# A change to a kernel

A Trainium2 kernel in raw Bass. Each change is traced through the code before it is run; then its result is given, and at the end why.

## The inputs

The reference program's inputs, by name, type and shape:

~~~text
x: float32 [2, 1024, 256]
ctx_1024: float32 [2, 154, 256]
L0_xattn_Wq: float32 [256, 256]
L0_xattn_b_q: float32 [256]
L0_xattn_Wk: float32 [256, 256]
L0_xattn_b_k: float32 [256]
L0_xattn_Wv: float32 [256, 256]
L0_xattn_b_v: float32 [256]
L0_xattn_Wo: float32 [256, 256]
L0_xattn_b_o: float32 [256]
L0_ffn_fast_b: float32 [16, 16]
L0_ffn_w_fc: float32 [1024, 256]
L0_ffn_w_proj: float32 [256, 1024]
L0_ffn_u: float32 [1024, 16]
L0_ffn_v: float32 [16, 256]
L0_ffn_gate: float32 []
L1_xattn_wq_w: float32 [256, 256]
L1_xattn_wk_w: float32 [256, 256]
L1_xattn_wv_w: float32 [256, 256]
L1_xattn_dense_w: float32 [256, 256]
L1_xattn_wq_b: float32 [256]
L1_xattn_wk_b: float32 [256]
L1_xattn_wv_b: float32 [256]
L1_xattn_dense_b: float32 [256]
L1_ffn_w_queries: float32 [256, 256]
L1_ffn_keys: float32 [4, 128, 2, 32]
L1_ffn_down_embed: float32 [4096, 256]
L1_ffn_up_embed: float32 [4096, 256]
L1_ffn_w_gate: float32 [512, 256]
L1_ffn_w_up: float32 [512, 256]
L1_ffn_w_down: float32 [256, 512]
L2_xattn_Wq: float32 [256, 256]
L2_xattn_Wk: float32 [256, 256]
L2_xattn_Wv: float32 [256, 256]
L2_xattn_Wo: float32 [256, 256]
L2_ffn_gate_weight: float32 [8, 256]
L2_ffn_w_gate: float32 [8, 128, 256]
L2_ffn_w_up: float32 [8, 128, 256]
L2_ffn_w_down: float32 [8, 256, 128]
L2_ffn_ws_gate: float32 [256, 256]
L2_ffn_ws_up: float32 [256, 256]
L2_ffn_ws_down: float32 [256, 256]
L3_xattn_Wq: float32 [256, 256]
L3_xattn_bq: float32 [256]
L3_xattn_Wk: float32 [256, 256]
L3_xattn_bk: float32 [256]
L3_xattn_Wv: float32 [256, 256]
L3_xattn_bv: float32 [256]
L3_xattn_Wo: float32 [256, 256]
L3_xattn_bo: float32 [256]
L3_ffn_Wg: float32 [256, 8]
L3_ffn_We: float32 [8, 256, 256]
L3_ffn_be: float32 [8, 256]
~~~

## The kernel

This version passes the check below. Parts that the changes do not touch are left out, as marked.

~~~python
from contextlib import ExitStack
import concourse.bass as bass
import numpy as np
from concourse import mybir
FP, BF, U32 = mybir.dt.float32, mybir.dt.bfloat16, mybir.dt.uint32
ALU, ACT, AX = mybir.AluOpType, mybir.ActivationFunctionType, mybir.AxisListType
P = 128
STOP = None
B, T, D = 2, 1024, 256
S = 154
H, DH = 16, 16
KT = D // P
NCH, CH = 4, 512
TI = CH // P
SR = S - P
SP_ = 160
G4 = 4
EPS = 1e-5
HID0, RANK = 1024, 16
NKEY, TOPK, PH, NEXP1, INTER = 128, 8, 4, 4096, 512
E2, M2 = 8, 10
E3 = 8
U = SP_ // 16
EXT = T + SP_
TOPC = 6
RING, GRP = 16, 4
NG = PH * TOPK // GRP
Q_PARTS, K_PARTS = (0, 0, 0, 1, 1, 1, 2), (0, 1, 2, 0, 1, 2, 0)
NB = len(Q_PARTS)
MROW = NB * DH
SWAP = [lane ^ 1 for lane in range(32)]
MAX_UNITS = [(i, h, min(h + 6, H)) for i in range(TI) for h in range(0, H, 6)]
NU = len(MAX_UNITS)
STEPS = dict(kv=4, attn=(3, 5, 1, 3), ffn1=8, ffn2=((0, 1) * 5, 2))
ATTN_PACK = dict(wq=KT * D, wk=KT * D, wv=KT * D, wo=KT * D, bq=2, bk=2, bv=D, bo=D)
CORR_PACK = ATTN_PACK
# ... lines 37 to 40 left out
CONST_PACK = dict(ident=P, mask8=8, padrow=1, iota8=8, selh=4 * 32, valid=SP_)
LATE_PACK = dict(iota=T, ctxr=KT * B * SP_)
ROPE_PACK = dict(cos=T, sin=T)
def columns(pack):
    at, out = 0, {}
    for name, n in pack.items():
        out[name] = slice(at, at + n)
        at += n
    return out, at
def schedule():
    out = [("kv", 0, 0)] + [("attn", 0, c) for c in range(NCH)]
    out += [("tern", 0, 0)] + [("ffn0", 0, c) for c in range(NCH)]
    out += [("kv", 1, 0), ("attn", 1, 0), ("attn", 1, 1)]
    for c in range(2, NCH):
        out += [("ffn1", 1, c - 2), ("attn", 1, c)]
    out += [("ffn1", 1, NCH - 2), ("ffn1", 1, NCH - 1), ("kv", 2, 0)]
    for c in range(0, NCH, 2):
        out += [("attn", 2, c), ("attn", 2, c + 1), ("ffn2", 2, c), ("ffn2", 2, c + 1)]
# ... lines 59 to 65 left out
def build(nc, io, stop=None):
    phases = schedule()[:stop]
    fronts = [n for n, (kind, _, _) in enumerate(phases) if kind in ("attn", "ffn0", "ffn1", "ffn2", "q3", "ffn3")]
    front_of = {n: f for f, n in enumerate(fronts)}
    def instance(n):
        return sum(p[0] == phases[n][0] for p in phases[:n])
    def next_front(n):
        f = sum(m <= n for m in fronts)
        if f >= len(fronts):
            return None
        m = fronts[f]
        kind, b, _ = phases[n]
        if phases[m][0] == "ffn3" and phases[m - 1][0] == "out3":
            return f if kind == "out3" and b == 1 else None
        return f if n == (fronts[f - 1] if f else 0) else None
    def stack_of(n):
        return n + 1 if n + 1 < len(phases) and phases[n + 1][0] == "attn" else None
    def stacks_before(f):
        return sum(phases[m][0] == "attn" for m in fronts[:f])
    ctx = ExitStack()
    with ctx:
        def sb(name, shape, dt=FP):
            return ctx.enter_context(nc.sbuf_tensor(name, shape, dt))
        def sem(name):
            return ctx.enter_context(nc.semaphore(name))
        x_sb = sb("x_sb", [P, NCH * TI, D])
        xa = sb("xa", [P, TI, D])
        xg = [sb(f"xg{i}", [P, TI, D]) for i in range(3)]
        xt = [sb(f"xt{i}", [P, KT, CH]) for i in range(2)]
        stats = sb("stats", [P, TI, 6])
        mv = sb("mv", [P, TI, 2])
        vare, stdev, rstd = sb("vare", [P, TI]), sb("stdev", [P, TI]), sb("rstd", [P, TI])
        AC, AN = columns(ATTN_PACK)
        CC, CN = columns(CORR_PACK)
# ... lines 100 to 103 left out
        KC, KN = columns(CONST_PACK)
        RN, (LC, LN) = columns(ROPE_PACK)[1], columns(LATE_PACK)
        const = sb("const", [P, KN])
        ctxt = sb("ctxt", [P, KT, B * S])
        wattn = sb("wattn", [P, max(AN, CN)])
        wf = sb("wf", [P, max(4096, F1N, F2N, F3N)])
        bufA = sb("bufA", [P, 8832])
        bufB = sb("bufB", [P, 10240])
        ringb = sb("ring", [P, RING * 2 * D])
        prob = [sb(f"prob{c}", [P, P]) for c in range(NCH)]
        rowid = [sb(f"rowid{c}", [P, P], U32) for c in range(NCH)]
        mt = sb("mt", [H, CH], BF)
        m4 = sb("m4", [P, TI, H])
        bqs = sb("bqs", [P, 2])
        psum = ctx.enter_context(nc.psum_tensor("psum", [P, 8, 512], FP))
        scrq = nc.dram_tensor("scr_queries", (3, D, CH), BF).ap()
        scrk = nc.dram_tensor("scr_keys", (3, D, B * SP_), BF).ap()
        scr1 = nc.dram_tensor("scr_corr", (4, P, T + 16), FP).ap()
        scr2 = nc.dram_tensor("scr_roll", (32, 2 * T), FP).ap()
        scrv = nc.dram_tensor("scr_v", (B, SP_, D), FP).ap()
        def bank(i):
            return psum[:, i, :]
# ... lines 126 to 131 left out
        def w(name, kt=KT, where=wattn, cols=AC):
            return where[:, cols[name]].rearrange("p (k n) -> p k n", k=kt)
        def keys(b):
            at = b * H * SP_ // 2
            return bufB[:, at:at + H * SP_ // 2].bitcast(BF).rearrange("p (h k) -> p h k", h=H)
        VA_AT = H * SP_
        QS_AT = VA_AT + 4 * 512
        QP_AT = QS_AT + H * CH // 2
        queries = bufB[:, QS_AT:QP_AT].bitcast(BF).rearrange("p (h n) -> p h n", h=H)
        qparts = bufB[:, QP_AT:QP_AT + 3 * CH].bitcast(BF).rearrange("p (z g n) -> p z g n", z=3, g=2)
        def vmain(b):
            return bufB[:, VA_AT + b * 512:VA_AT + (b + 1) * 512]
        def vrest(b):
            at = VA_AT + 1024 + b * 512
            return bufB[:, at:at + 512].rearrange("p (g n) -> p g n", g=G4)
        ld_const, ld_x, ld_ctx, ld_rope = sem("ld_const"), sem("ld_x"), sem("ld_ctx"), sem("ld_rope")
        ld_attn = sem("ld_attn")
        ld_f0, ld_f1, ld_f2, ld_f3 = sem("ld_f0"), sem("ld_f1"), sem("ld_f2"), sem("ld_f3")
        ends = {e: sem(f"end_{e}") for e in ("pe", "act", "dve")}
        ld_late = sem("ld_late")
        fr_var, fr_std, fr_xn, fr_tp, fr_ev = (sem(s) for s in ("fr_var", "fr_std", "fr_xn", "fr_tp", "fr_ev"))
        kv_k, kv_kt, kv_v, kv_z, kv_m, kv_p, kv_wr, kv_rd = (
            sem(s) for s in ("kv_k", "kv_kt", "kv_v", "kv_z", "kv_m", "kv_p", "kv_wr", "kv_rd"))
        sk_q, sk_f, sk_p, sk_wr, sk_rd = (sem(s) for s in ("sk_q", "sk_f", "sk_p", "sk_wr", "sk_rd"))
        at_p1, at_mx, at_mt, at_mts, at_mr, at_s2, at_ex, at_pv = (
            sem(s) for s in ("at_p1", "at_mx", "at_mt", "at_mts", "at_mr", "at_s2", "at_ex", "at_pv"))
        at_ou, at_tt, at_on, at_tb, at_ot, at_wo = (
            sem(s) for s in ("at_ou", "at_tt", "at_on", "at_tb", "at_ot", "at_wo"))
        tn_w, tn_z, tn_zs, tn_u, tn_nat, tn_tp, tn_ev = (
            sem(s) for s in ("tn_w", "tn_z", "tn_zs", "tn_u", "tn_nat", "tn_tp", "tn_ev"))
        f0_h, f0_r, f0_sq, f0_y, f0_x = (sem(s) for s in ("f0_h", "f0_r", "f0_sq", "f0_y", "f0_x"))
        f1_q, f1_qt, f1_sim, f1_tk, f1_g, f1_sg, f1_hm, f1_y, f1_x = (
            sem(s) for s in ("f1_q", "f1_qt", "f1_sim", "f1_tk", "f1_g", "f1_sg", "f1_hm", "f1_y", "f1_x"))
        f1_sc, f1_se, f1_idx, f1_dot, f1_ew, f1_acc = (
            sem(s) for s in ("f1_sc", "f1_se", "f1_idx", "f1_dot", "f1_ew", "f1_acc"))
        gathered = [sem(f"gathered{i}") for i in range(RING // GRP)]
        f2_lg, f2_sc, f2_g, f2_sg, f2_hm, f2_y, f2_x = (
            sem(s) for s in ("f2_lg", "f2_sc", "f2_g", "f2_sg", "f2_hm", "f2_y", "f2_x"))
        f3_lg, f3_ls, f3_ex, f3_gt, f3_gp, f3_gs, f3_b, f3_y, f3_x = (
            sem(s) for s in ("f3_lg", "f3_ls", "f3_ex", "f3_gt", "f3_gp", "f3_gs", "f3_b", "f3_y", "f3_x"))
        k3_k, k3_kt, k3_v, k3_vs, k3_wr, k3_rd, k3_st = (
            sem(s) for s in ("k3_k", "k3_kt", "k3_v", "k3_vs", "k3_wr", "k3_rd", "k3_st"))
        q3_q, q3_s = sem("q3_q"), sem("q3_s")
        co_c, co_s, co_wr, co_rd, co_m = (sem(s) for s in ("co_c", "co_s", "co_wr", "co_rd", "co_m"))
        tp_c, tp_n, tp_e, tp_r, tp_wr, tp_rd = (sem(s) for s in ("tp_c", "tp_n", "tp_e", "tp_r", "tp_wr", "tp_rd"))
        o3_o, o3_s, o3_y, o3_x = (sem(s) for s in ("o3_o", "o3_s", "o3_y", "o3_x"))
        own_dve, own_act, own_pool = sem("own_dve"), sem("own_act"), sem("own_pool")
        stored, end_pool = sem("stored"), sem("end_pool")
        block = ctx.enter_context(nc.Block())
        def normed(f):
            kind, _, c = phases[fronts[f]]
            return xg[c % 3] if kind == "ffn1" else xa
        def enter(eng, me, n):
            if n:
                for e, s in ends.items():
                    if e != me:
                        eng.wait_ge(s, n)
        def leave(eng, me):
            eng.drain().then_inc(ends[me], 1)
        class Own:
            def __init__(self, eng, s):
                self.eng, self.s, self.n = eng, s, 0
            def mark(self, ins):
                self.n += 1
                ins.then_inc(self.s, 1)
            def wait(self):
                self.eng.wait_ge(self.s, self.n)
            def link(self, ins):
                self.mark(ins)
                self.wait()
        def A(at, n):
            return bufA[:, at:at + n]
        probs = [A(2560 * i, 2560).rearrange("p (h n) -> p h n", h=5) for i in range(2)]
        oun = A(5120, 2048).rearrange("p (g n) -> p g n", g=G4)
# ... lines 206 to 212 left out
        kparts = A(2048, 3 * B * SP_).bitcast(BF).rearrange("p (z g b s) -> p z g b s", z=3, g=2, b=B)
        rope = sb("rope", [P, max(RN, LN)])
        late = rope
        iota = late[:, LC["iota"]]
        ctxr = late[:, LC["ctxr"]].rearrange("p (k n) -> p k n", k=KT)
        fc_t = wf[:, 0:2048].rearrange("p (k n) -> p k n", k=KT)
        proj_t = wf[:, 2048:4096].rearrange("p (m n) -> p m n", m=8)
        raw0 = ringb[:, 0:F0N]
        fcnat = raw0[:, F0["fc"]].rearrange("p (m n) -> p m n", m=8)
        projnat = raw0[:, F0["proj"]].rearrange("p (o n) -> p o n", o=2)
        TN = 0
        utg = raw0[:, F0["ut"]]
        lowv = A(TN, D)
        absum, hi_th, lo_th, sclip = A(TN + D, 10), A(TN + D + 10, 10), A(TN + D + 20, 10), A(TN + D + 30, 10)
        tplus, tminus = A(TN + D + 64, 1024), A(TN + D + 64 + 1024, 1024)
        hid0r = A(0, 4096).rearrange("p (m n) -> p m n", m=8)
        hid0 = A(4096, 4096).rearrange("p (m n) -> p m n", m=8)
        def f0(name):
            return raw0[:, F0[name]]
        def w1(name, kt=KT):
            return w(name, kt, wf, F1)
        q1 = A(0, 1024).rearrange("p (g n) -> p g n", g=2)
        sg1 = A(1024, 1024).rearrange("p (g n) -> p g n", g=2)
        hm1 = A(2048, 2048).rearrange("p (m n) -> p m n", m=4)
        topv = A(4096, 256).rearrange("p (a r k) -> p a r k", a=2, k=TOPK)
        topi = A(4352, 256).bitcast(U32).rearrange("p (a r k) -> p a r k", a=2, k=TOPK)
        topf = A(4608, 256).rearrange("p (a r k) -> p a r k", a=2, k=TOPK)
        sums = A(4864, 1024).rearrange("p (r i j) -> p r i j", r=16, i=TOPK)
        best = A(6912, 128).rearrange("p (r k) -> p r k", r=16)
        pos = A(0, 128).bitcast(U32)
        pside = [A(128 + 128 * z, 128).bitcast(U32) for z in range(2)]
        psidef = [A(384 + 128 * z, 128) for z in range(2)]
        pick = [A(640 + 128 * z, 128) for z in range(2)]
        rowf = A(896, 128)
        eq = [A(4864 + 1024 * z, 1024).rearrange("p (r k j) -> p r k j", r=16, k=TOPK) for z in range(2)]
        ex1 = A(7040, 128)
        esum, erec = A(7168, 16), A(7184, 16)
        dots, ew, ewu, ewd = (sb(s, [P, 4, GRP]) for s in ("dots", "ew", "ewu", "ewd"))
        ones4, minus4, base4 = (sb(s, [P, GRP]) for s in ("ones4", "minus4", "base4"))
        ring = ringb[:, :].rearrange("p (s n) -> p s n", s=RING)
        def w2(name, kt=KT):
            return w(name, kt, wf, F2)
        sg2 = A(0, 1024).rearrange("p (g n) -> p g n", g=2)
        hm2 = A(1024, 5120).rearrange("p (m n) -> p m n", m=M2)
        sc2 = A(6144, 32)
        tv2 = A(6176, 32).rearrange("p (i k) -> p i k", i=TI)
        ti2 = A(6208, 32).bitcast(U32).rearrange("p (i k) -> p i k", i=TI)
        tf2 = A(6240, 32).rearrange("p (i k) -> p i k", i=TI)
        s2 = [A(6272 + 8 * z, 4) for z in range(4)]
        comb2 = [A(6304 + 32 * z, 32).rearrange("p (i e) -> p i e", i=TI) for z in range(3)]
        def w3(name, kt=KT):
            return w(name, kt, wf, F3)
        ex3 = A(0, 32)
        lg3 = A(32, 32).rearrange("p (i e) -> p i e", i=TI)
        mx3 = A(64, 4)
        tv3 = A(96, 32).rearrange("p (i k) -> p i k", i=TI)
        ti3 = A(128, 32).bitcast(U32).rearrange("p (i k) -> p i k", i=TI)
        tf3 = A(160, 32).rearrange("p (i k) -> p i k", i=TI)
        pr3 = A(192, 32)
        s3 = [A(224 + 8 * z, 4) for z in range(4)]
        comb3 = [A(256 + 32 * z, 32).rearrange("p (i e) -> p i e", i=TI) for z in range(3)]
        gate3 = A(256, 32)
        gatet = A(512, 512)
        k3t = A(0, 2 * B * SP_).rearrange("p (g n) -> p g n", g=2)
        v3m = A(1024, 512).rearrange("p (b n) -> p b n", b=B)
        v3r = A(1536, 512).rearrange("p (b n) -> p b n", b=B)
        v3s = A(2048, 4 * U * 16).rearrange("p (a u d) -> p a u d", a=4, u=U)
        qx = A(0, 2 * EXT).rearrange("p (g n) -> p g n", g=2)
        c1 = [A(2400 + 1040 * g, 1040) for g in range(2)]
        c2 = [A(4480 + 1024 * g, 1024) for g in range(2)]
        cor = A(6528, T)
        rolls = A(0, 4 * (T + SP_))
# ... lines 285 to 288 left out
        def kst(b, g):
            return bufB[:, (2 * b + g) * U * P:(2 * b + g + 1) * U * P].rearrange("p (u n) -> p u n", u=U)
        def vst(b, g):
            at = 4 * U * P + (2 * b + g) * U * P
            return bufB[:, at:at + U * P].rearrange("p (u n) -> p u n", u=U)
        def roll(a):
            return rolls[:, a * (T + SP_):(a + 1) * (T + SP_)]
        @block.tensor
        def _(eng):
            mm = eng.matmul
            def front(f):
                if f is None:
                    return
                eng.wait_ge(fr_xn, TI * (f + 1))
                if f:
                    eng.wait_ge(fr_ev, KT * f)
                if stacks_before(f):
                    eng.wait_ge(sk_p, stacks_before(f))
                for kt in range(KT):
                    for i in range(TI):
                        ins = eng.transpose(psum[:, 6 + kt, i * P:(i + 1) * P], normed(f)[:, i, kt * P:(kt + 1) * P], ident)
                    ins.then_inc(fr_tp, 1)
            def stack(n):
                if n is None:
                    return
                f = front_of[n]
                eng.wait_ge(fr_ev, KT * (f + 1))
                for g in range(2):
                    for kt in range(KT):
                        ins = mm(bank(6 + g), w("wq")[:, kt, g * P:(g + 1) * P], xt[f % 2][:, kt, :], start=kt == 0, stop=kt == KT - 1)
                ins.then_inc(sk_q, 1)
# ... lines 320 to 344 left out
            def attn(n, layer, c):
# ... lines 346 to 349 left out
                for u, (i, h0, h1) in enumerate(MAX_UNITS):
# ... lines 351 to 353 left out
                    for h in range(h0, h1):
                        z, at = (h - h0) // 3, (h - h0) % 3 * S
                        ins = mm(psum[:, pair + z, at:at + S], queries[0:MROW, h, i * P:(i + 1) * P], keys(b)[0:MROW, h, 0:S],
                                 start=True, stop=True)
                    ins.then_inc(at_p1, 1)
# ... lines 359 to 364 left out
                def weigh(G):
                    eng.wait_ge(at_ex, 12 * k + 3 * G + 3)
                    if G:
                        eng.wait_ge(at_ou, 4 * k + G)
                    p = probs[G % 2]
                    mm(bank(5), vrest(b)[:, G, :], p[:, 4, :], start=True, stop=False, skip_group_check=True)
                    for j in range(4):
                        h = 4 * G + j
                        ins = mm(psum[32 * j:32 * j + 32, 5, :], vmain(b)[:, h * 32:h * 32 + 32], p[:, j, :],
                                 start=False, stop=True, skip_group_check=True)
                    ins.then_inc(at_pv, 1)
# ... lines 376 to 436 left out
            def ffn0(n, c):
# ... lines 438 to 448 left out
                for i in range(TI):
# ... lines 450 to 453 left out
                    ins.then_inc(f0_y, 1)
            def ffn1(n, c):
                k, x = instance(n), xt[front_of[n] % 2]
                enter(eng, "pe", n)
# ... lines 458 to 560 left out
            def q3(n, c):
                k, x = instance(n), xt[front_of[n] % 2]
                enter(eng, "pe", n)
                eng.wait_ge(fr_ev, KT * (front_of[n] + 1))
                for g in range(2):
                    for kt in range(KT):
                        ins = mm(bank(g), w("wq", KT, wattn, CC)[:, kt, g * P:(g + 1) * P], x[:, kt, :], start=kt == 0, stop=kt == KT - 1)
                ins.then_inc(q3_q, 1)
                front(next_front(n))
# ... lines 570 to 603 left out
            for n, (kind, layer, c) in enumerate(phases):
                {"kv": lambda: kv(n, layer), "attn": lambda: attn(n, layer, c), "tern": lambda: tern(n),
                 "ffn0": lambda: ffn0(n, c), "ffn1": lambda: ffn1(n, c), "ffn2": lambda: ffn2(n, c), "ffn3": lambda: ffn3(n, c),
                 "kv3": lambda: kv3(n), "q3": lambda: q3(n, c), "corr": lambda: corr(n, layer), "top": lambda: enter(eng, "pe", n),
                 "out3": lambda: out3(n, layer)}[kind]()
                leave(eng, "pe")
        @block.scalar
        def _(eng):
            act = eng.activation
            own = Own(eng, own_act)
            def front(f):
                if f is None:
                    return
                for kt in range(KT):
                    eng.wait_ge(fr_tp, KT * f + kt + 1)
                    act(xt[f % 2][:, kt, :], bank(6 + kt), ACT.Copy).then_inc(fr_ev, 1)
            def stack(n):
                if n is None or phases[n][1] == 2:
                    return
                eng.wait_ge(sk_q, instance(n) + 1)
                for g in range(2):
                    act(qf[:, g, :], bank(6 + g), ACT.Identity, bias=bqs[:, g:g + 1], scale=0.25).then_inc(sk_f, 1)
                    act(qparts[:, 0, g, :], bank(6 + g), ACT.Identity, bias=bqs[:, g:g + 1], scale=0.25).then_inc(sk_f, 1)
            def deviation(f):
                if f is None:
                    return
                eng.wait_ge(fr_var, f + 1)
                act(stdev[:, :], vare[:, :], ACT.Sqrt).then_inc(fr_std, 1)
# ... lines 632 to 650 left out
                def unload(G):
                    eng.wait_ge(at_pv, 4 * k + G + 1)
                    act(oun[:, G, :], bank(5), ACT.Copy).then_inc(at_ou, 1)
# ... lines 654 to 685 left out
            def ffn0(n, c):
                k = instance(n)
                enter(eng, "act", n)
                deviation(next_front(n))
                for m in range(8):
                    eng.wait_ge(f0_h, 8 * k + m + 1)
                    act(hid0r[:, m, :], bank(m % 4), ACT.Relu).then_inc(f0_r, 1)
                front(next_front(n))
            def ffn1(n, c):
                k = instance(n)
                enter(eng, "act", n)
# ... lines 697 to 700 left out
                for m in range(4):
                    eng.wait_ge(f1_g, 4 * k + m + 1)
                    act(sg1[:, m % 2, :], bank(4), ACT.Silu).then_inc(f1_sg, 1)
                eng.wait_ge(f1_sc, k + 1)
                act(ex1[:, :], ex1[:, :], ACT.Exp).then_inc(f1_se, 1)
                front(next_front(n))
                stack(stack_of(n))
# ... lines 708 to 720 left out
            def ffn3(n, c):
                k = instance(n)
                enter(eng, "act", n)
                deviation(next_front(n))
                eng.wait_ge(f3_ls, k + 1)
                act(ex3[:, :], ex3[:, :], ACT.Exp).then_inc(f3_ex, 1)
                eng.wait_ge(f3_gp, k + 1)
                act(gatet[0:E3, :], psum[0:E3, 4, :], ACT.Copy).then_inc(f3_gs, 1)
                front(next_front(n))
            def kv3(n):
                enter(eng, "act", n)
                eng.wait_ge(k3_k, 1)
                for g in range(2):
                    for b in range(B):
                        act(k3t[:, g, b * SP_:b * SP_ + S], psum[:, g, b * S:(b + 1) * S], ACT.Identity,
                            bias=wattn[:, CC["bk"].start + g:CC["bk"].start + g + 1]).then_inc(k3_kt, 1)
                eng.wait_ge(k3_v, 1)
                for b in range(B):
                    act(v3m[:, b, :], psum[:, 2 + b, 0:D], ACT.Copy).then_inc(k3_vs, 1)
                    act(v3r[0:32, b, :], psum[0:32, 2 + b, D:2 * D], ACT.Copy).then_inc(k3_vs, 1)
            def q3(n, c):
                k = instance(n)
                enter(eng, "act", n)
                deviation(next_front(n))
                eng.wait_ge(q3_q, k + 1)
                at = (c % 2) * CH
                for g in range(2):
                    bias = wattn[:, CC["bq"].start + g:CC["bq"].start + g + 1]
                    act(qx[:, g, at:at + CH], bank(g), ACT.Identity, bias=bias)
                    if c % 2 == 0:
                        act(qx[:, g, T:EXT], psum[:, g, 0:SP_], ACT.Identity, bias=bias)
                front(next_front(n))
            def corr(n, b):
                enter(eng, "act", n)
                for g in range(2):
                    eng.wait_ge(co_c, 2 * b + g + 1)
                    act(c1[g][:, 0:T], psum[:, 2 * g:2 * g + 2, :].rearrange("p a n -> p (a n)"), ACT.Copy).then_inc(co_s, 1)
                    act(c1[g][:, T:T + 16], psum[:, 2 * g, 0:16], ACT.Copy).then_inc(co_s, 1)
            def top(n):
                enter(eng, "act", n)
                eng.wait_ge(tp_n, 1)
                act(topw[0:32, 0:8], topw[0:32, 0:8], ACT.Exp).then_inc(tp_e, 1)
            def out3(n, b):
                enter(eng, "act", n)
                deviation(next_front(n))
                for g in range(2):
                    for N in range(2):
                        eng.wait_ge(o3_o, 4 * b + 2 * g + N + 1)
                        act(ot3[:, g, N * 512:(N + 1) * 512], bank(2 * g + N), ACT.Copy).then_inc(o3_s, 1)
                front(next_front(n))
            for n, (kind, layer, c) in enumerate(phases):
                {"kv": lambda: kv(n, layer), "attn": lambda: attn(n, layer, c), "tern": lambda: tern(n),
                 "ffn0": lambda: ffn0(n, c), "ffn1": lambda: ffn1(n, c), "ffn2": lambda: ffn2(n, c), "ffn3": lambda: ffn3(n, c),
                 "kv3": lambda: kv3(n), "q3": lambda: q3(n, c), "corr": lambda: corr(n, layer), "top": lambda: top(n),
                 "out3": lambda: out3(n, layer)}[kind]()
                leave(eng, "act")
        @block.vector
        def _(eng):
            own = Own(eng, own_dve)
            tt, ts, stt = eng.tensor_tensor, eng.tensor_scalar, eng.scalar_tensor_tensor
            def cast(ap, shape):
                return ap.broadcast_to(shape)
            gather = dict(named=0, dotted=0, added=0)
            def accumulate():
                g = gather["added"]
                c, i, base = g // (TI * NG), g // NG % TI, GRP * (g % (RING // GRP))
                x = x_sb[:, c * TI + i, :]
                eng.wait_ge(f1_ew, g + 1)
                if g:
                    eng.wait_ge(f1_acc, g)
                for j in range(GRP):
                    ins = stt(x, ring[:, base + j, D:2 * D], ew[:, g % 4, j:j + 1], x, ALU.mult, ALU.add)
                    if j < GRP - 1:
                        own.link(ins)
                ins.then_inc(f1_acc, 1)
                gather["added"] += 1
            def gather_steps(count):
                for _ in range(count):
                    g = gather["dotted"]
                    if g == gather["named"]:
                        return
                    c, i, base = g // (TI * NG), g // NG % TI, GRP * (g % (RING // GRP))
                    eng.wait_ge(gathered[g % (RING // GRP)], 16 * GRP * (g // (RING // GRP) + 1))
                    for j in range(GRP):
                        row = ring[:, base + j, 0:D]
                        ins = eng.tensor_tensor_reduce(row, xg[c % 3][:, i, :], row, 1.0, 0.0, ALU.mult, ALU.add, dots[:, g % 4, j:j + 1])
                    ins.then_inc(f1_dot, 1)
                    gather["dotted"] += 1
                    if g > gather["added"]:
                        accumulate()
            def gather_all(c):
                if c < 0:
                    return
                gather_steps(max(0, (c + 1) * TI * NG - gather["dotted"]))
                if gather["added"] < (c + 1) * TI * NG:
                    accumulate()
                eng.wait_ge(f1_acc, (c + 1) * TI * NG)
            def front(f):
                if f is None:
                    return
                kind, layer, c = phases[fronts[f]]
                if (kind, layer) == ("attn", 2):
                    gather_all(c)
                if kind == "ffn1":
                    gather_all(c - 3)
                for i in range(TI):
# ... lines 827 to 830 left out
                own.wait()
                ts(vare[:, :], mv[:, :, 1], EPS, None, ALU.add).then_inc(fr_var, 1)
                eng.wait_ge(fr_std, f + 1)
                own.link(eng.reciprocal(rstd[:, :], stdev[:, :]))
                if f:
                    eng.wait_ge(fr_tp, KT * f)
                for i in range(TI):
                    ts(normed(f)[:, i, :], x_sb[:, c * TI + i, :], mv[:, i, 0:1], rstd[:, i:i + 1], ALU.subtract, ALU.mult)\
                        .then_inc(fr_xn, 1)
            def add_x(c, i, src):
                return tt(x_sb[:, c * TI + i, :], x_sb[:, c * TI + i, :], src, ALU.add)
            def split(src, parts):
                own.link(tt(src, src, parts[0], ALU.subtract))
                own.link(eng.tensor_copy(parts[1], src))
                return tt(parts[2], src, parts[1], ALU.subtract)
            def stack(n):
                if n is None:
                    return
                k, (_, layer, c) = instance(n), phases[n]
                if layer == 2:
                    eng.wait_ge(sk_q, k + 1)
                    at = (c % 2) * CH
                    cos, sin = rope[:, at:at + CH], rope[:, T + at:T + at + CH]
                    for g in range(2):
                        own.mark(stt(qf[:, g, :], bank(6 + g), 0.25, cos, ALU.mult, ALU.mult))
                        own.link(eng.stream_shuffle(qsw, bank(6 + g), SWAP))
                        own.link(stt(qsw, qsw, 0.25, sin, ALU.mult, ALU.mult))
                        own.link(tt(qf[:, g, :], qf[:, g, :], qsw, ALU.add))
                    own.link(eng.tensor_copy(qparts[:, 0], qf))
                else:
                    eng.wait_ge(sk_f, 4 * (k + 1))
                split(qf, [qparts[:, z] for z in range(3)]).then_inc(sk_p, 1)
            def kv(n, layer):
# ... lines 864 to 874 left out
                if layer == 2:
# ... lines 876 to 881 left out
                    own.wait()
                    own.link(tt(kts, kts, ksw, ALU.add))
                own.link(eng.tensor_copy(kparts[:, 0], kts))
                split(kts, [kparts[:, z] for z in range(3)]).then_inc(kv_p, 1)
# ... lines 886 to 896 left out
            def attn(n, layer, c):
# ... lines 898 to 914 left out
                for i in range(TI):
                    eng.wait_ge(at_tt, 4 * k + i + 1)
                    sums_and_values = psum[:, i, :].rearrange("p (h n) -> p h n", h=H)
                    own.link(eng.reciprocal(oden[:, i, :], sums_and_values[:, :, DH]))
                    tt(onorm[:, i, :].rearrange("p (h d) -> p h d", h=H), sums_and_values[:, :, 0:DH],
                       cast(oden[:, i, :].unsqueeze(2), [P, H, DH]), ALU.mult).then_inc(at_on, 1)
# ... lines 921 to 925 left out
            def tern(n):
                enter(eng, "dve", n)
                eng.wait_ge(ld_f0, 16)
                ts(utg[0:RANK, :], utg[0:RANK, :], f0("gate")[0:RANK, :], None, ALU.mult).then_inc(tn_w, 1)
                own.mark(eng.tensor_reduce(absum[:, 0:8], fcnat, AX.X, ALU.add, apply_absolute_value=True))
                own.link(eng.tensor_reduce(absum[:, 8:10], projnat, AX.X, ALU.add, apply_absolute_value=True))
                own.mark(ts(sclip[:, 0:8], absum[:, 0:8], 1.0 / D, 1e-5, ALU.mult, ALU.max))
                own.link(ts(sclip[:, 8:10], absum[:, 8:10], 1.0 / HID0, 1e-5, ALU.mult, ALU.max))
                own.mark(ts(hi_th, sclip, 0.5, None, ALU.mult))
                own.link(ts(lo_th, sclip, -0.5, None, ALU.mult))
                for r in range(10):
                    nat, n_ = (fcnat[:, r, :], D) if r < 8 else (projnat[:, r - 8, :], HID0)
                    own.mark(ts(tplus[:, 0:n_], nat, hi_th[:, r:r + 1], sclip[:, r:r + 1], ALU.is_gt, ALU.mult))
                    own.link(ts(tminus[:, 0:n_], nat, lo_th[:, r:r + 1], sclip[:, r:r + 1], ALU.is_lt, ALU.mult))
                    if r < 8:
                        own.link(tt(nat, tplus[:, 0:n_], tminus[:, 0:n_], ALU.subtract))
                        eng.wait_ge(tn_u, r + 1)
                        tt(nat, nat, psum[:, 1 + r % 2, 0:D], ALU.add).then_inc(tn_nat, 1)
                    else:
                        tt(nat, tplus[:, 0:n_], tminus[:, 0:n_], ALU.subtract).then_inc(tn_nat, 1)
                        eng.wait_ge(tn_nat, r + 1)
            def ffn0(n, c):
                k = instance(n)
                enter(eng, "dve", n)
                front(next_front(n))
                for m in range(8):
                    eng.wait_ge(f0_r, 8 * k + m + 1)
                    tt(hid0[:, m, :], hid0r[:, m, :], hid0r[:, m, :], ALU.mult).then_inc(f0_sq, 1)
                for i in range(TI):
                    eng.wait_ge(f0_y, 4 * k + i + 1)
                    add_x(c, i, psum[:, 4 + i % 2, 0:D]).then_inc(f0_x, 1)
            def ffn1(n, c):
# ... lines 958 to 960 left out
                for i in range(TI):
                    eng.wait_ge(f1_sim, 4 * k + i + 1)
                    for p in range(2):
                        for h in range(PH):
                            own.mark(eng.max(topv[:, p, i * PH + h, :], psum[:, 2 * (i % 2) + p, h * NKEY:(h + 1) * NKEY]))
                    own.wait()
                    for p in range(2):
# ... lines 968 to 976 left out
                R = 16
                own.link(tt(sums, cast(topv[:, 0].unsqueeze(3), [P, R, 8, 8]), cast(topv[:, 1].unsqueeze(2), [P, R, 8, 8]), ALU.add))
                for r in range(R):
                    own.mark(eng.max(best[:, r, :], sums[:, r].rearrange("p i j -> p (i j)")))
                own.wait()
                ex = ex1.rearrange("p (r k) -> p r k", r=R)
                tt(ex, best, cast(best[:, :, 0:1], [P, R, 8]), ALU.subtract).then_inc(f1_sc, 1)
                for r in range(R):
                    own.mark(eng.max_index(pos[:, r * 8:r * 8 + 8], best[:, r, :], sums[:, r].rearrange("p i j -> p (i j)")))
                own.wait()
                own.mark(ts(pside[0], pos, 3, None, ALU.logical_shift_right))
                own.link(ts(pside[1], pos, 7, None, ALU.bitwise_and))
                for z in range(2):
                    own.mark(eng.tensor_copy(psidef[z], pside[z]))
# ... lines 991 to 1000 left out
                own.wait()
                own.link(stt(rowf, pick[0], float(NKEY), pick[1], ALU.mult, ALU.add))
                ts(rowid[c][:, :], rowf, float(NEXP1 - 1), None, ALU.min).then_inc(f1_idx, 1)
                eng.wait_ge(f1_se, k + 1)
                own.link(eng.reduce_sum(esum, ex, AX.X))
                own.link(eng.reciprocal(erec, esum))
                tt(prob[c][:, :].rearrange("p (r k) -> p r k", r=R), ex, cast(erec.unsqueeze(2), [P, R, 8]), ALU.mult).then_inc(f1_idx, 1)
                for i in range(TI):
                    eng.wait_ge(f1_y, 4 * k + i + 1)
                    own.mark(add_x(c, i, psum[:, i, 0:D]))
                own.wait()
                stack(stack_of(n))
                gather["named"] += TI * NG
                gather_steps(STEPS["ffn1"])
            def ffn2(n, c):
                k = instance(n)
# ... lines 1017 to 1019 left out
                best_two(sc2, tv2, ti2, tf2)
                own.link(tt(s2[0], tv2[:, :, 0], tv2[:, :, 1], ALU.add))
                own.link(ts(s2[1], s2[0], 1e-20, None, ALU.add))
                own.link(eng.reciprocal(s2[2], s2[1]))
                own.link(ts(s2[3], s2[2], 2.5, None, ALU.mult))
                spread(comb2, tv2, tf2, s2[3])
                for m in range(M2):
# ... lines 1027 to 1030 left out
                for y in range(TI * 9):
# ... lines 1032 to 1036 left out
                    ins = add_x(c, i, src) if e == 8 else stt(
                        x_sb[:, c * TI + i, :], src, comb2[0][:, i, e:e + 1], x_sb[:, c * TI + i, :], ALU.mult, ALU.add)
                    ins.then_inc(f2_x, 1)
                    if e == 8:
                        gather_steps(STEPS["ffn2"][1])
            def best_two(src, tv, ti, tf):
                for i in range(TI):
                    own.mark(eng.max(tv[:, i, :], src[:, i * 8:(i + 1) * 8]))
                own.wait()
                for i in range(TI):
                    own.mark(eng.max_index(ti[:, i, :], tv[:, i, :], src[:, i * 8:(i + 1) * 8]))
                own.wait()
                own.link(eng.tensor_copy(tf, ti))
            def spread(comb, tv, tf, scale):
                shape = [P, TI, 8]
                for r in range(2):
                    own.mark(tt(comb[r], cast(tf[:, :, r:r + 1], shape), cast(iota8.unsqueeze(1), shape), ALU.is_equal))
                own.wait()
                for r in range(2):
                    own.mark(tt(comb[r], comb[r], cast(tv[:, :, r:r + 1], shape), ALU.mult))
                own.wait()
                own.link(tt(comb[2], comb[0], comb[1], ALU.add))
                own.link(tt(comb[0], comb[2], cast(scale.unsqueeze(2), shape), ALU.mult))
            def ffn3(n, c):
# ... lines 1061 to 1070 left out
                own.link(eng.reduce_sum(s3[0], ex, AX.X))
                own.link(eng.reciprocal(s3[1], s3[0]))
                own.link(tt(pr3.rearrange("p (i e) -> p i e", i=TI), ex, cast(s3[1].unsqueeze(2), shape), ALU.mult))
                best_two(pr3, tv3, ti3, tf3)
                own.link(tt(s3[2], tv3[:, :, 0], tv3[:, :, 1], ALU.add))
                own.link(eng.reciprocal(s3[3], s3[2]))
                spread(comb3, tv3, tf3, s3[3])
                eng.sem_inc(f3_gt, 1)
                for y in range(TI * 4):
# ... lines 1080 to 1083 left out
                    for r in range(2):
                        e = 2 * (y % 4) + r
                        ins = stt(x_sb[:, c * TI + i, :], psum[:, y % 4, r * D:(r + 1) * D], comb3[0][:, i, e:e + 1],
                                  x_sb[:, c * TI + i, :], ALU.mult, ALU.add)
                        if r == 0:
                            own.link(ins)
# ... lines 1090 to 1111 left out
            def top(n):
# ... lines 1113 to 1115 left out
                own.link(eng.tensor_copy(cor[r, :], psum[r, 4:6, :].rearrange("p a n -> p (a n)")))
                own.link(eng.max(topm[r, :], cor[r, :]))
                own.mark(eng.max_index(topj[r, :], topm[r, :], cor[r, :]))
                tt(topw[r, :], topm[r, :], cast(topm[r, 0:1], [32, 8]), ALU.subtract).then_inc(tp_n, 1)
                own.wait()
                own.link(eng.tensor_copy(topjf[r, :], topj[r, :]))
                own.link(ts(topjf[r, :], topjf[r, :], -1.0, float(T), ALU.mult, ALU.add))
                own.link(ts(topm[r, :], topjf[r, :], float(T), float(T), ALU.is_ge, ALU.mult))
                own.link(tt(topjf[r, :], topjf[r, :], topm[r, :], ALU.subtract))
                eng.wait_ge(tp_e, 1)
                own.link(eng.reduce_sum(rsum3[r, 0:1], topw[r, 0:TOPC], AX.X))
                own.link(eng.reciprocal(rsum3[r, 1:2], rsum3[r, 0:1]))
                own.link(ts(topw[r, :], topw[r, :], rsum3[r, 1:2], None, ALU.mult))
                for k in range(TOPC):
                    out = rollw if k == 0 else rollt[k % 2]
                    own.link(ts(out[r, :], iota[r, :], topjf[r, k:k + 1], topw[r, k:k + 1], ALU.is_equal, ALU.mult))
                    if k:
                        own.link(tt(rollw[r, :], rollw[r, :], out[r, :], ALU.add))
                eng.sem_inc(tp_r, 1)
            def out3(n, b):
                enter(eng, "dve", n)
                front(next_front(n))
                for i in range(8):
                    eng.wait_ge(o3_y, 8 * b + i + 1)
                    add_x(2 * b, i, psum[:, 4 + i % 2, 0:D]).then_inc(o3_x, 1)
            def q3(n):
                enter(eng, "dve", n)
                front(next_front(n))
            for n, (kind, layer, c) in enumerate(phases):
                {"kv": lambda: kv(n, layer), "attn": lambda: attn(n, layer, c), "tern": lambda: tern(n),
                 "ffn0": lambda: ffn0(n, c), "ffn1": lambda: ffn1(n, c), "ffn2": lambda: ffn2(n, c), "ffn3": lambda: ffn3(n, c),
                 "kv3": lambda: kv3(n), "q3": lambda: q3(n), "corr": lambda: enter(eng, "dve", n), "top": lambda: top(n),
                 "out3": lambda: out3(n, layer)}[kind]()
                leave(eng, "dve")
        @block.gpsimd
        def _(eng):
            own = Own(eng, own_pool)
            for b in range(B):
                own.mark(eng.memset(vmain(b).rearrange("p (h n) -> p h n", h=H)[:, :, DH:32], 1.0))
                own.mark(eng.memset(vrest(b), 0.0))
            own.mark(eng.memset(ones4[:, :], 1.0))
            own.mark(eng.memset(minus4[:, :], -1.0))
            own.mark(eng.memset(base4[:, :], float(np.exp(-1.0))))
            own.wait()
            for b in range(B):
                for j in range(4):
                    ins = eng.memset(vrest(b)[32 * j:32 * j + SR, :, j * 32 + DH:j * 32 + 32], 1.0)
            ins.then_inc(kv_z, 1)
            def fetch(g):
                c, s, at = g // (TI * NG), g % (RING // GRP), g % (TI * NG) * GRP
                if at == 0:
                    eng.wait_ge(f1_idx, 2 * (c + 1))
                if g >= RING // GRP:
                    eng.wait_ge(f1_acc, g - RING // GRP + 1)
                for j in range(GRP):
                    eng.indirect_dma_start(ring[:, s * GRP + j, :], None, io["table"],
                                           bass.IndirectOffsetOnAxis(ap=rowid[c][:, at + j:at + j + 1], axis=0))\
                        .then_inc(gathered[s], 16)
            def weights(g):
                c, s, at = g // (TI * NG), g % 4, g % (TI * NG) * GRP
                op = eng.tensor_tensor
                eng.wait_ge(f1_dot, g + 1)
                if g >= 4:
                    eng.wait_ge(f1_acc, g - 3)
                own.mark(op(ewd[:, s, :], base4[:, :], dots[:, s, :], ALU.pow))
                own.link(op(ewu[:, s, :], dots[:, s, :], prob[c][:, at:at + GRP], ALU.mult))
                own.link(op(ewd[:, s, :], ewd[:, s, :], ones4[:, :], ALU.add))
                own.link(op(ewd[:, s, :], ewd[:, s, :], minus4[:, :], ALU.pow))
                op(ew[:, s, :], ewu[:, s, :], ewd[:, s, :], ALU.mult).then_inc(f1_ew, 1)
            groups, behind = sum(p[0] == "ffn1" for p in phases) * TI * NG, RING // GRP - 1
            for g in range(groups + behind):
                if g < groups:
                    fetch(g)
                if behind <= g < groups + behind and groups:
                    weights(g - behind)
            eng.drain().then_inc(end_pool, 1)
        @block.sync
        def _(eng):
            loads = {}
            def load(dst, src, s):
                loads[s.name] = (s, loads.get(s.name, (s, 0))[1] + 16)
                eng.dma_start(dst, src).then_inc(s, 16)
            def last(kind, layer):
                ns = [n for n, p in enumerate(phases) if p[0] == kind and p[1] == layer]
                return max(ns) if ns else None
            def after(n):
                for s in ends.values():
                    eng.wait_ge(s, n + 1)
            def stack(n):
                if n is None:
                    return
                k = instance(n)
                eng.wait_ge(sk_p, k + 1)
                eng.dma_start(scrq.rearrange("z (g p) n -> p (z g) n", p=P),
                              qparts.rearrange("p z g n -> p (z g) n")).then_inc(sk_wr, 16)
                eng.wait_ge(sk_wr, 16 * (k + 1))
                if k:
                    eng.wait_ge(at_s2, 12 * k)
                for z in range(NB):
                    eng.dma_start(queries[z * DH:(z + 1) * DH], scrq[Q_PARTS[z]].rearrange("(h d) n -> d h n", d=DH))\
                        .then_inc(sk_rd, 16)
            load(x_sb[:, :, :], io["x"].rearrange("(i p) d -> p i d", p=P), ld_x)
            load(const[:, :], io["const"], ld_const)
            load(ctxt[:, :, :].rearrange("p k n -> p (k n)"), io["ctxt"], ld_ctx)
            load(wattn[:, 0:AN], io["attn0"], ld_attn)
            load(raw0, io["ffn0"], ld_f0)
            load(rope[:, :], io["rope"], ld_rope)
            for n, (kind, layer, c) in enumerate(phases):
                if kind == "kv":
                    enter(eng, "sp", n)
# ... lines 1226 to 1261 left out
                if kind == "top":
# ... lines 1263 to 1266 left out
                    for a in range(4):
                        src = bass.AP(scr2.tensor, 8 * a * 2 * T + T - SP_ - 15, [[2 * T, 8], [1, 16], [1, T + SP_]])
                        eng.dma_start(roll(a), src).then_inc(tp_rd, 16)
                if kind == "ffn3" or (stop is not None and n == len(phases) - 1):
                    eng.wait_ge(ends["dve"], n + 1)
                    for q in ([c] if kind == "ffn3" else range(NCH)):
                        eng.dma_start(io["out"].rearrange("(i p) d -> p i d", p=P)[:, q * TI:(q + 1) * TI, :],
                                      x_sb[:, q * TI:(q + 1) * TI, :]).then_inc(stored, 16)
                if kind == "attn" and n == last("attn", layer):
                    after(n)
                    if layer < 2:
# ... lines 1278 to 1282 left out
                if n == last("ffn0", 0):
                    after(n)
                    load(wf[:, 0:F1N], io["ffn1"], ld_f1)
                if n == last("ffn1", 1):
                    after(n)
                    load(wf[:, 0:F2N], io["ffn2"], ld_f2)
# ... lines 1289 to 1295 left out
def packed(widths, **arrays):
    cols, n = columns(widths)
    out = np.zeros((P, n), np.float32)
    for name, a in arrays.items():
        a = np.asarray(a, np.float32).reshape(a.shape[0], -1)
        out[:a.shape[0], cols[name]] = a
    return out
def by_rows(w):
    w = np.asarray(w)
    return w.reshape(-1, P, w.shape[1]).transpose(1, 0, 2)
def per_feature(b):
    return np.asarray(b).reshape(2, P).T
def on_all(row):
    return np.broadcast_to(np.asarray(row).reshape(1, -1), (P, np.size(row)))
# ... lines 1310 to 1327 left out
def kernel(**inputs):
# ... lines 1329 to 1332 left out
    def attention(wq, wk, wv, wo, bq, bk, bv, bo):
        return packed(ATTN_PACK, wq=by_rows(wq), wk=by_rows(wk), wv=by_rows(wv), wo=by_rows(wo), bq=per_feature(bq),
                      bk=per_feature(bk), bv=on_all(bv), bo=on_all(bo))
# ... lines 1336 to 1353 left out
    for h in range(PH):
        keys[:, h, :, h, :] = f1["keys"][h].transpose(1, 2, 0)
    arrays["ffn1"] = packed(FFN1_PACK, wq=by_rows(f1["w_queries"].T), keys=keys.reshape(2, P, 512).transpose(1, 0, 2),
                            wg=by_rows(f1["w_gate"].T), wu=by_rows(f1["w_up"].T), wd=by_rows(f1["w_down"].T))
    arrays["table"] = np.concatenate([f1["down_embed"], f1["up_embed"]], axis=1)
# ... lines 1359 to 1366 left out
    for name, v in arrays.items():
        ins[f"in_{name}"] = np.ascontiguousarray(v)
        io[name] = nc.dram_tensor(f"in_{name}", v.shape, FP, kind="ExternalInput").ap()
    io["out"] = nc.dram_tensor("out", (B * T, D), FP, kind="ExternalOutput").ap()
# ... lines 1371 to 1374 left out
~~~

## The check

Each version is built for the chip and then run in the instruction-level simulator with its race detector on. The run must end, and the outputs must be finite and agree with the reference within bounds. A version can fail by a data race, a semaphore race, a deadlock, NaN or inf, wrong values, a read of memory that it has not written, or a refusal by the build. The simulator fills memory that was never written with NaN and refuses most reads of bytes that still belong to an earlier tile.

## Change 1, to the kernel above

~~~diff
--- before.py
+++ after.py
@@ -162,8 +162,8 @@
         f0_h, f0_r, f0_sq, f0_y, f0_x = (sem(s) for s in ("f0_h", "f0_r", "f0_sq", "f0_y", "f0_x"))
         f1_q, f1_qt, f1_sim, f1_tk, f1_g, f1_sg, f1_hm, f1_y, f1_x = (
             sem(s) for s in ("f1_q", "f1_qt", "f1_sim", "f1_tk", "f1_g", "f1_sg", "f1_hm", "f1_y", "f1_x"))
-        f1_sc, f1_se, f1_idx, f1_dot, f1_ew, f1_acc = (
-            sem(s) for s in ("f1_sc", "f1_se", "f1_idx", "f1_dot", "f1_ew", "f1_acc"))
+        f1_sc, f1_se, f1_idx, f1_dot, f1_ex, f1_acc = (
+            sem(s) for s in ("f1_sc", "f1_se", "f1_idx", "f1_dot", "f1_ex", "f1_acc"))
         gathered = [sem(f"gathered{i}") for i in range(RING // GRP)]
         f2_lg, f2_sc, f2_g, f2_sg, f2_hm, f2_y, f2_x = (
             sem(s) for s in ("f2_lg", "f2_sc", "f2_g", "f2_sg", "f2_hm", "f2_y", "f2_x"))
@@ -247,8 +247,8 @@
         eq = [A(4864 + 1024 * z, 1024).rearrange("p (r k j) -> p r k j", r=16, k=TOPK) for z in range(2)]
         ex1 = A(7040, 128)
         esum, erec = A(7168, 16), A(7184, 16)
-        dots, ew, ewu, ewd = (sb(s, [P, 4, GRP]) for s in ("dots", "ew", "ewu", "ewd"))
-        ones4, minus4, base4 = (sb(s, [P, GRP]) for s in ("ones4", "minus4", "base4"))
+        dots, edot, wdot, ew = (sb(s, [P, 4, GRP]) for s in ("dots", "edot", "wdot", "ew"))
+        base4 = sb("base4", [P, GRP])
         ring = ringb[:, :].rearrange("p (s n) -> p s n", s=RING)
         def w2(name, kt=KT):
             return w(name, kt, wf, F2)
@@ -785,7 +785,12 @@
                 g = gather["added"]
                 c, i, base = g // (TI * NG), g // NG % TI, GRP * (g % (RING // GRP))
                 x = x_sb[:, c * TI + i, :]
-                eng.wait_ge(f1_ew, g + 1)
+                s, at = g % 4, g % (TI * NG) * GRP
+                eng.wait_ge(f1_ex, g + 1)
+                own.mark(tt(wdot[:, s, :], dots[:, s, :], prob[c][:, at:at + GRP], ALU.mult))
+                own.link(ts(edot[:, s, :], edot[:, s, :], 1.0, None, ALU.add))
+                own.link(eng.reciprocal(edot[:, s, :], edot[:, s, :]))
+                own.link(tt(ew[:, s, :], wdot[:, s, :], edot[:, s, :], ALU.mult))
                 if g:
                     eng.wait_ge(f1_acc, g)
                 for j in range(GRP):
@@ -1153,8 +1158,6 @@
             for b in range(B):
                 own.mark(eng.memset(vmain(b).rearrange("p (h n) -> p h n", h=H)[:, :, DH:32], 1.0))
                 own.mark(eng.memset(vrest(b), 0.0))
-            own.mark(eng.memset(ones4[:, :], 1.0))
-            own.mark(eng.memset(minus4[:, :], -1.0))
             own.mark(eng.memset(base4[:, :], float(np.exp(-1.0))))
             own.wait()
             for b in range(B):
@@ -1171,23 +1174,16 @@
                     eng.indirect_dma_start(ring[:, s * GRP + j, :], None, io["table"],
                                            bass.IndirectOffsetOnAxis(ap=rowid[c][:, at + j:at + j + 1], axis=0))\
                         .then_inc(gathered[s], 16)
-            def weights(g):
-                c, s, at = g // (TI * NG), g % 4, g % (TI * NG) * GRP
-                op = eng.tensor_tensor
+            def exponential(g):
                 eng.wait_ge(f1_dot, g + 1)
-                if g >= 4:
-                    eng.wait_ge(f1_acc, g - 3)
-                own.mark(op(ewd[:, s, :], base4[:, :], dots[:, s, :], ALU.pow))
-                own.link(op(ewu[:, s, :], dots[:, s, :], prob[c][:, at:at + GRP], ALU.mult))
-                own.link(op(ewd[:, s, :], ewd[:, s, :], ones4[:, :], ALU.add))
-                own.link(op(ewd[:, s, :], ewd[:, s, :], minus4[:, :], ALU.pow))
-                op(ew[:, s, :], ewu[:, s, :], ewd[:, s, :], ALU.mult).then_inc(f1_ew, 1)
-            groups, behind = sum(p[0] == "ffn1" for p in phases) * TI * NG, RING // GRP - 1
-            for g in range(groups + behind):
-                if g < groups:
-                    fetch(g)
-                if behind <= g < groups + behind and groups:
-                    weights(g - behind)
+                eng.tensor_tensor(edot[:, g % 4, :], base4[:, :], dots[:, g % 4, :], ALU.pow).then_inc(f1_ex, 1)
+            groups = sum(p[0] == "ffn1" for p in phases) * TI * NG
+            for g in range(groups):
+                fetch(g)
+                if g >= 2:
+                    exponential(g - 2)
+            for g in range(max(0, groups - 2), groups):
+                exponential(g)
             eng.drain().then_inc(end_pool, 1)
         @block.sync
         def _(eng):
~~~

### Trace

1. The hunks, in order.
 - Semaphores: `f1_ew` goes and `f1_ex` comes.
 - Buffers: `ewu`, `ewd`, `ones4`, `minus4` go; `edot`, `wdot` come; `dots`, `ew`, `base4` keep their shapes.
 - Vector `accumulate`: waits `f1_ex`, then computes `wdot`, `edot`+1, its reciprocal and `ew` on slot `g % 4`.
 - Pool prologue: two memsets go.
 - Pool body: `weights` becomes `exponential`, without `f1_acc` wait or own links, and the lag drops from 3 groups to 2, with a two-group tail.

2. Names, space and legality. Each of the four `[P, 4, GRP]` tiles takes 64 bytes per partition, as before, and two 16-byte tiles go, so SBUF shrinks. In the printed lines `f1_ew`, `ones4`, `minus4`, `ewu` and `ewd` are used only where the diff removes them. `prob`, `ts`, `tt` and `own` are in scope of `accumulate`. `s` and `at` are locals there. All new operands are fp32 in SBUF, starting at partition 0, and `reciprocal`, `tensor_scalar` with `None` and `tensor_tensor` on Vector are forms already used. Pool keeps `tensor_tensor` with `ALU.pow` on SBUF operands, as the old first line did. Nothing here for the build to refuse.

3. Arithmetic. `edot` = exp(-1)^dot = exp(-dot). Vector forms 1+exp(-dot), inverts it, and multiplies by dot*prob. The old code did the same with `pow` to -1. Indices: g=0 gives c=0, at=0; g=37 gives c=1, s=1, at=20; g=127 gives c=3, s=3, at=124, and 124+4=128 is the width of `prob[c]`. The result is the same weight.

4. Is `base4` ready? Its memset is marked as the fifth Pool mark (two per b for two b, plus one), and `own.wait()` waits for 5. Every `exponential` follows.

5. Read of `edot` by Vector. `accumulate` waits `f1_ex >= g+1`. The increment sits on the `pow` instruction itself, so completion covers the write. Could `exponential(g+1)` supply the count for g? Both increments come from Pool instructions in program order. The Trainium skill describes the Pool queue as strict FIFO per core, and an instruction as complete only when all eight cores have finished. An instruction's count needs its slowest core, and every core does g before g+1, so g cannot complete after g+1. Counts arrive in order.

6. Overwrite of `edot`: the wait `f1_acc >= g-3` is gone. Is anything left for slot reuse? `exponential(4)` writes slot 0, which `accumulate(0)` read and rewrote. Pool runs fetch(6) first, waiting `f1_acc >= 3`, so accumulates 0, 1, 2 are done. Middle: exponential(60) follows fetch(62), with `f1_acc >= 59`, while 57 suffices. Tail: exponential(126) and (127) follow fetch(127), with `f1_acc >= 124`; exponential(127) needs accumulate(123), which is the 124th. Exactly enough. Independently, `f1_dot >= g+1` comes from dot(g), which Vector issues after accumulate(g-4), whose `edot` operations were linked. Two separate orders cover the slot.

7. `dots` has two readers now. dot(g) rewrites slot `g % 4`; the earlier readers are exponential(g-4) on Pool and the `wdot` product on Vector. Vector issued accumulate(g-4) before dot(g): dot(4) follows accumulate(2), and accumulate(0) came earlier. That accumulate waited `f1_ex >= g-3`, so the Pool read is finished, and the `wdot` mark is covered by the next link, because `own.wait` waits for the whole count `n`.

8. Same-engine read-after-write on `dots`. The Trainium skill warns that on Vector the drain between operations does not make such a read safe without a semaphore. Vector's `wdot` product reads columns written by `tensor_tensor_reduce`. The chain is: dot(g)'s last instruction increments `f1_dot`; Pool waits on it before its `pow`; the `pow` increments `f1_ex`; Vector waits on that. Vector is FIFO, so the three earlier columns precede the fourth. The read is closed through Pool.

9. `prob[c]` was formerly read by Pool and is now read by its writer, Vector. Its write carries `then_inc(f1_idx, 1)`, the second for the chunk. Pool's fetch at `at == 0` waits `f1_idx >= 2*(c+1)`, and exponential(32c) comes after that fetch in Pool's program. Hence `f1_ex >= 32c+1` implies the write landed. No second write of any `prob[c]` occurs, as there is one ffn1 per chunk.

10. Vector's inner chain. `wdot` is marked, `edot`+1 is linked: after this both are complete. The reciprocal is linked, then `ew` linked, so each input has landed, and the four `stt` read `ew` after the link. Is the old `ew` slot free when rewritten before `wait_ge(f1_acc, g)`? accumulate(g-1) had waited `f1_acc >= g-1`. At g=4 that is 3, so accumulate(0)'s `stt` are finished. `wdot` was consumed by a linked instruction long before.

11. Deadlock at start. Pool: fetch(0), fetch(1), fetch(2), exponential(0), fetch(3), exponential(1), fetch(4). Vector: dot(0), dot(1), accumulate(0). accumulate(0) needs exponential(0), which needs dot(0) only. fetch(4) waits `f1_acc >= 1`, met by accumulate(0). Middle, g=20: accumulate(20) needs exponential(20), behind fetch(22), which needs `f1_acc >= 19`, that is accumulate(18), already issued. Does the shorter lag add a dependence to fetch? fetch(g+1) now sits behind dot(g-2); but it already waited for accumulate(g-3), which Vector issues after dot(g-2). Nothing new, except fetch(3) behind dot(0), which needs only fetch(0).

12. Chunk boundary. `TI * NG` is 4*8=32. While Pool blocks in fetch(32) on `f1_idx >= 4`, exponentials through 29 are out; formerly weights only through 28. Whatever count the unseen attn lines pass to `gather_steps`, accumulate(g) now needs fetch(g+2) instead of fetch(g+3), a strictly weaker demand. `gather_all` is eased alike.

13. Last trips. With 128 groups the loop ends after exponential(125); the tail issues 126 and 127. dot(127) then accumulate(126), and `gather_all(3)` calls accumulate(127), needing `f1_ex >= 128`: 126 from the loop plus 2. With zero groups both ranges are empty.

14. The extra own marks inside `accumulate` land among other marks in attn and ffn2. The counter is cumulative and incremented only by Vector, so later waits become wider, never too small. The left-out lines of attn and ffn2 do not alter this counting.

15. Weighing. No fault appeared. The riskiest new access is `edot[:, g % 4, :]`, rewritten by Pool with the explicit wait removed; it is closed by `eng.wait_ge(f1_acc, g - RING // GRP + 1)` in `fetch` and by `eng.wait_ge(f1_dot, g + 1)`. Next is Vector's read of `prob[c]`, closed by the `f1_idx` wait through `f1_ex`. The forecast is a pass, with some doubt left for unseen uses of removed names.

Verdict before the run: it passes the check (chance of passing: 93 in 100).

### Result

The version passed the check.

## Why change 1 passed

A near version failed with a data race:

~~~text
RaceCondition: Single-core race (core 0)
READ(dots) without proper synchronization with prior op WRITE(dots) which is DVE instruction #607, but this READ is only synchronized with DVE instructions through #605.
Prior Instruction I-6762 : DVE TENSOR_TENSOR_REDUCE wait:S[gathered0]>=64 out=[dt.float32@ring_set:[[8192, 128], [1, 256]], dt.float32@dots_set:[[16, 128], [1, 1]]] in=[dt.float32@xg0_set:[[1024, 128], [1, 256]], dt.float32@ring_set:[[8192, 128], [1, 256]], 0, 1] isa_opcode=174 verify=True op_name=TENSOR_TENSOR_REDUCE rd1_en=True subdim=0 shape=CustomDveShape.TTSS imm2=0.0 row=1 perf_max=0 stateful=False 
[cut]
~~~

From that version to this one:

~~~diff
--- before.py
+++ after.py
@@ -787,6 +787,6 @@
                 x = x_sb[:, c * TI + i, :]
                 s, at = g % 4, g % (TI * NG) * GRP
+                eng.wait_ge(f1_ex, g + 1)
                 own.mark(tt(wdot[:, s, :], dots[:, s, :], prob[c][:, at:at + GRP], ALU.mult))
-                eng.wait_ge(f1_ex, g + 1)
                 own.link(ts(edot[:, s, :], edot[:, s, :], 1.0, None, ALU.add))
                 own.link(eng.reciprocal(edot[:, s, :], edot[:, s, :]))
~~~

The fragile place is Vector's own read of `dots` in `accumulate`. The last instruction of each group's `tensor_tensor_reduce` loop increments only `f1_dot`; it is never marked on `own`, and Vector never waits on `f1_dot`. For group 0 the only way back is Pool: `exponential` waits `f1_dot >= g + 1` and increments `f1_ex` on its `pow`. The line `eng.wait_ge(f1_ex, g + 1)` stands before the `wdot` product, so the `dots` writes are complete when Vector reads them.

The near version has the same product one line above that wait. Its message reports a READ of `dots` against DVE instruction #607, a `TENSOR_TENSOR_REDUCE`, with the reader synchronized only through #605. The reader is likely the `wdot` product, the only `dots` access that moved across the wait. The wait `gathered0>=64` and `xg0` point to group 0.

The deciding rule is the one that the message enforces, and the Trainium skill's page on the Vector engine gives a like warning: on Vector, program order and the automatic drain between operations do not make a same-engine read-after-write safe without a wait or an explicit drain. The kernel before the change had Pool form this product after its own `f1_dot` wait. Slot reuse of `edot` is held by the `f1_acc` wait in `fetch` and by `f1_dot`. The chip itself: not run.

The trace in hindsight. Step 8 decided it: it followed `dots` through `f1_dot`, Pool's `pow` and `f1_ex` back to Vector, exactly the order whose loss the near version shows. Step 15 ranked `edot` reuse above it, though step 6 had closed that twice. The printed numbers recount correctly, 124 for exponential(127) and 126 plus 2 for the tail included.

Step 11's "Nothing new, except fetch(3)" is unproven where `gather_all` issues accumulate(31) before dot(32): fetch(35) then newly sits behind dot(32). Whether that happens rests on left-out calls; the completed run settles that no deadlock arose. Step 14's "do not alter this counting" speaks of unseen lines. The pass also settles the doubt about unseen uses of removed names.

To carry over. When a computation moves onto the engine that produced its input, check that the reader still waits on something that proves that producer complete, here Pool's `f1_ex`, and that the wait stands before the first read and not merely before the first read of the other engine's output.
